# Graph neural network with attention over 6250 nodes and 200000 edges

A Trainium2 kernel in raw Bass, and a series of changes to it. Each change is traced through the code, then its result is given.

The kernel writes the edges into `records` and builds, 16 nodes at a time, a matrix of edge counts between nodes. On the fast path the sync engine loads the records of a window, Pool and the vector engine turn them into one-hot tiles, the tensor engine multiplies these into PSUM banks 0 to 3, and the scalar engine copies the result into one of two halves of `stage`. While one half fills, the other is stored to `counts`, and the tensor engine transposes it through banks 4 to 7 into `linked_sb`, which is stored to `linked`. A slower path serves graphs in which a group of eight nodes has more than `CAP` records, and the flag `fast` chooses between the two on every engine. Counting semaphores with initial credits order the engines, and `phase_end` makes all five meet between phases before the attention layers read the counts.

## The inputs

The reference program's inputs, by name, type and shape:

~~~text
x: float32 [6250, 64]
src: int32 [200000]
dst: int32 [200000]
edge_weight1: float32 [200000, 1]
L1_gnn_W1: float32 [64, 32]
L1_gnn_a_src1: float32 [32]
L1_gnn_a_dst1: float32 [32]
L1_gnn_b1: float32 [32]
L1_gnn_W2: float32 [32, 64]
L1_gnn_a_src2: float32 [64]
L1_gnn_a_dst2: float32 [64]
L1_gnn_b2: float32 [64]
L2_gnn_weight: float32 [64, 64]
L2_gnn_att: float32 [128]
L2_gnn_bias: float32 [64]
L3_gnn_W1: float32 [129, 128]
L3_gnn_b1: float32 [128]
L3_gnn_W2: float32 [257, 64]
L3_gnn_b2: float32 [64]
~~~

## The kernel

This version passes the check below. Parts that the changes do not touch are left out, as marked.

~~~python
import concourse.bass as bass
from concourse import mybir
from contextlib import ExitStack
N = 6250
E = 200000
D = 64
BLK = 128
NB = -(-N // BLK)
NP = NB * BLK
CHUNKS = 7
CB = NB // CHUNKS
CW = CB * BLK
HALF = CW // 2
NH = 2 * CHUNKS
GRP = 7
NGRP = NB // GRP
QW = HALF // 4
NQ = NP // QW
QC = CW // QW
WIN = 16
NWIN = NP // WIN
HT = 16
TILES = -(-E // (BLK * HT)) * HT
G = -(-TILES // BLK)
FULL = (E // BLK) // BLK
KEY = 64
A0 = 25
A1 = NB - A0
BQ = NWIN // 4
SUB = 8
SUBS = BLK // SUB
ST = 3
CAP = ST * BLK
PACK = 512
WS = 7
LN_EPS = 1e-5
DEN_EPS = 1e-16
NORM_EPS = 1e-12
SLOPE = 0.2
fp32 = mybir.dt.float32
fp16 = mybir.dt.float16
bf16 = mybir.dt.bfloat16
i32 = mybir.dt.int32
ALU = mybir.AluOpType
ACT = mybir.ActivationFunctionType
AX = mybir.AxisListType
def gnn_kernel(nc, ap, out):
    ctx = ExitStack()
    with ctx:
        def sb(name, shape, dt):
            return ctx.enter_context(nc.sbuf_tensor("sb_" + name, shape, dt))
        def sem(name):
            return ctx.enter_context(nc.semaphore(name))
        counts = nc.dram_tensor("counts", (NH + 1, BLK, NB, HALF), fp16, kind="Internal").ap()
        linked = nc.dram_tensor("linked", (NQ + 4, QW, NP), fp16, kind="Internal").ap()
        bounds_dram = nc.dram_tensor("bounds_dram", (2, NWIN), i32, kind="Internal").ap()
        records = nc.dram_tensor("records", (TILES * BLK + PACK, 2), fp32, kind="Internal").ap()
        starts_dram = nc.dram_tensor("starts_dram", (2 * NWIN,), i32, kind="Internal").ap()
        X = sb("X", [BLK, NB, D], fp32)
        ident = sb("ident", [BLK, BLK], fp32)
        ident16 = sb("ident16", [BLK, BLK], fp16)
        zero16 = sb("zero16", [BLK, BLK], fp16)
        iota_f = sb("iota_f", [BLK, BLK], fp32)
        iota_b = sb("iota_b", [BLK, BLK], fp16)
        zero_b = sb("zero_b", [BLK, 4 * NB], bf16)
        ones = sb("ones", [BLK, BLK], fp32)
# ... lines 67 to 70 left out
        deg = sb("deg", [BLK, NB], fp32)
        sub_rows = sb("sub_rows", [BLK, 2, SUBS], fp32)
        misfit = sb("misfit", [BLK, 4], fp32)
        ARENA = 184 * 1024
        arena = sb("arena", [BLK, ARENA // 4], fp32)
        def view(offset, shape, dt):
            size = 2 if dt in (fp16, bf16) else 4
            for s in shape[1:]:
                size *= s
            words = -(-size // 4)
            assert offset % 4 == 0 and offset + 4 * words <= ARENA, (offset, shape)
            v = arena[0:shape[0], offset // 4:offset // 4 + words]
            if dt != fp32:
                v = v.bitcast(dt)
            if len(shape) == 3:
                v = v[:, 0:shape[1] * shape[2]].rearrange("p (a b) -> p a b", a=shape[1])
            if len(shape) == 4:
                v = v[:, 0:shape[1] * shape[2] * shape[3]].rearrange("p (a b c) -> p a b c", a=shape[1], b=shape[2])
            return v, offset + 4 * words
        psum = ctx.enter_context(nc.psum_tensor("psum", [BLK, 8, 512], fp32))
        def banks(first, count):
            return psum[:, first:first + count, :].rearrange("p k n -> p (k n)")
        SL = 4
# ... lines 94 to 129 left out
        hl_max, o = view(o, [BQ, 8], fp32)
        hl_int, o = view(o, [BQ, 8], i32)
        assert o <= 2 * NB * HALF * 2
        ea_rest, o = view(0, [BLK, G * BLK], fp32)
        ea_part, o = view(o, [BLK, G * BLK], fp32)
        ea3, o = view(o, [BLK, 3, G * BLK], bf16)
        hist_b, o = view(o, [BLK, 2, G * BLK], bf16)
        hist_a, o = view(o, [BLK, 2, G * BLK], bf16)
        ints, _ = view(o, [BLK, 2, G * BLK], i32)
        hot_b, o = view(o, [BLK, 4, BLK * HT], bf16)
        hot_a, o = view(o, [BLK, 10, NB * HT], bf16)
        in_deg, o = view(o, [BLK, 1, NB], fp32)
        prefix, o = view(o, [BLK, 2, NB], fp32)
        sub_at, o = view(o, [SUBS, NB], i32)
        sub_num, o = view(o, [SUBS, NB], i32)
        sub_max, o = view(o, [SUBS, 2], fp32)
        misfit_top, o = view(o, [1, 1], fp32)
        assert o <= 2 * NB * HALF * 2
        phase_done = sem("phase_done")
        iotas_done = sem("iotas_done")
        pads_set = sem("pads_set")
        edges_in = sem("edges_in")
        x_in = sem("x_in")
        group_copied = sem("group_copied")
# ... lines 154 to 190 left out
        def phase_end(eng, k):
            eng.drain().then_inc(phase_done, 1)
            eng.wait_ge(phase_done, 5 * k)
        block = ctx.enter_context(nc.Block())
        halves16 = ident16[:].rearrange("p (t n) -> p t n", t=2)
        def ap1(v):
            return v.rearrange("p o n -> p (o n)")
        HIN, o = view(0, [BLK, NB, D], fp32)
# ... lines 199 to 202 left out
        HF, _ = view(at, [BLK, NB * (D + 1)], fp32)
# ... lines 204 to 210 left out
        US, _ = view(at, [BLK, NB, 2 * D], fp32)
        DE, _ = view(at - 4 * NP, [BLK, NB, 2], fp32)
# ... lines 213 to 219 left out
        TD = YE[:, 0, :]
        DET = YE[0:2, 1, :]
# ... lines 222 to 277 left out
        ROWS = CHUNKS * NB
        def load_counts(sp, L):
            with sp.Fori(0, CHUNKS) as c:
                for g in range(NGRP):
                    before = (0, -2, -1, 1, 2, 3, 4)[g]
                    sp.wait_ge(cnt_free, c * NGRP + (L * ROWS // GRP + 3 + before))
                    to = cnt[:, g % 3, :].rearrange("p (a t d) -> p a t d", a=GRP, t=2)
                    for t in range(2):
                        sp.dma_start(to[:, :, t, :], counts[bass.ds(c * 2 + (t + 1), 1), :, g * GRP:(g + 1) * GRP, :].rearrange("o b a d -> b (o a) d")
                                     ).then_inc(cnt_in[g], 16)
        def counts_of(g, j):
            return cnt[:, g % 3, j * CW:(j + 1) * CW]
        @block.sync
        def _(sp):
            sp.wait_ge(pads_set, 5)
            sp.dma_start(X[:, 0:NB - 1, :], ap['x'][0:(NB - 1) * BLK, :].rearrange("(a b) f -> b a f", b=BLK)).then_inc(x_in, 16)
            sp.dma_start(X[0:N - (NB - 1) * BLK, NB - 1, :], ap['x'][(NB - 1) * BLK:N, :]).then_inc(x_in, 16)
            whole = E // BLK - FULL * BLK
            for flat, to in ((ap['dst'], dst_i), (ap['src'], src_i), (ap['edge_weight1'].rearrange("e o -> (e o)"), raw[:, 4, :])):
# ... lines 297 to 309 left out
            for (_, _, w, a, d, _, wn, an, dn) in att:
                sp.dma_start(w[:], wn).then_inc(weights_in, 16)
                sp.dma_start(a[:], an.unsqueeze(1)).then_inc(weights_in, 16)
                sp.dma_start(d[:], dn.unsqueeze(1)).then_inc(weights_in, 16)
            sp.dma_start(W3a[:], ap['L3_gnn_W1'][0:BLK, :]).then_inc(weights_in, 16)
            sp.dma_start(W3b[0:1, :], ap['L3_gnn_b1'].unsqueeze(0)).then_inc(weights_in, 16)
            sp.dma_start(W3b[1:2, :], ap['L3_gnn_W1'][BLK:BLK + 1, :]).then_inc(weights_in, 16)
            sp.dma_start(W4[:], ap['L3_gnn_W2'][0:2 * BLK, :].rearrange("(t k) f -> k t f", t=2)).then_inc(weights_in, 16)
            for k in ('L1_gnn_b1', 'L1_gnn_b2', 'L2_gnn_bias', 'L3_gnn_b2'):
                sp.dma_start(row[k][:], ap[k].partition_broadcast(BLK)).then_inc(weights_in, 16)
            sp.dma_start(row['we2'][:], ap['L3_gnn_W2'][2 * BLK, :].partition_broadcast(BLK)).then_inc(weights_in, 16)
            sp.wait_ge(weights_in, 18 * 16)
            sp.wait_ge(x_in, 32)
            sp.wait_ge(record_ready, 1)
            rec3 = record.rearrange("p (g e) c -> p g (e c)", g=G)
            last_tiles = TILES - FULL * BLK
            sp.dma_start(records[0:FULL * BLK * BLK, :].rearrange("(g p e) c -> p g (e c)", p=BLK, e=BLK), rec3[:, 0:FULL, :]).then_inc(record_out, 16)
            sp.dma_start(records[FULL * BLK * BLK:TILES * BLK, :].rearrange("(p e) c -> p (e c)", e=BLK), rec3[0:last_tiles, FULL, :]).then_inc(record_out, 16)
            sp.wait_ge(record_out, 32)
            phase_end(sp, 1)
# ... lines 330 to 336 left out
            sp.wait_ge(starts_ready, 1)
            sp.dma_start(starts_dram.rearrange("(a j) -> j a", j=SUBS), sub_at[:], allow_slow_non_contiguous=True).then_inc(starts_out, 16)
            sp.wait_ge(starts_out, 16)
            sp.dma_start(starts[:, 0:2 * NWIN], starts_dram.rearrange("(o n) -> o n", o=1)).then_inc(starts_out, 16)
            sp.wait_ge(starts_out, 32)
            phase_end(sp, 3)
            fast = sp.value_load(starts[0:1, 2 * NWIN:2 * NWIN + 1], min_val=0, max_val=1)
            with sp.If(fast == 1):
                with sp.Fori(0, NWIN // WS) as i:
                    for s in range(WS):
                        sp.wait_ge(rel_ready, i * WS + s + 1)
                        packed = sp.value_load(starts[0:1, bass.ds(i * 2 * WS + 2 * s, 1)], min_val=0, max_val=(TILES * BLK - CAP) * PACK)
                        for k in range(2):
                            first = packed // PACK + packed % PACK if k else packed // PACK
                            sp.dma_start(rec[:, s, k, :], records[bass.ds(first, CAP), :].rearrange("(p t) c -> p (t c)", p=BLK)).then_inc(rec_in[s], 16)
            with sp.If(fast == 0):
                with sp.Fori(0, NH) as h:
                    sp.wait_ge(stage_ready, h + 2)
                    sp.dma_start(counts[bass.ds(h + 1, 1)].rearrange("o b a d -> b (o a d)"),
                                 ap1(stage[:, bass.ds(h % 2, 1), :])).then_inc(counts_out, 16)
                    with sp.Fori(0, 4) as q:
                        sp.wait_ge(linked_full, (h + 1) * 4 + q + 1)
                        sp.dma_start(linked[bass.ds(h * 4 + q + 4, 1)].rearrange("o d s -> d (o s)"),
                                     ap1(linked_sb[:, bass.ds(q % 2, 1), :])).then_inc(linked_out, 16)
                        sp.wait_ge(linked_out, (h * 4 + q + 1) * 16)
                        sp.sem_inc(linked_free, 1)
                    sp.wait_ge(counts_out, (h + 1) * 16)
                    sp.sem_inc(stage_free, 1)
            phase_end(sp, 4)
            phase_end(sp, 5)
            sp.sem_inc(cnt_free, 3)
            load_counts(sp, 0)
            phase_end(sp, 6)
# ... lines 370 to 392 left out
        def _(pool):
# ... lines 394 to 409 left out
            nc.gpsimd.memset(ones[:], 1.0)
            pool.drain().then_inc(iotas_done, 1)
            phase_end(pool, 1)
            phase_end(pool, 2)
            phase_end(pool, 3)
            nc.gpsimd.memset(stage[:, 1, :], 0.0)
            pool.drain().then_inc(stage_ready, 1)
            def self_loops(h):
                pool.wait_ge(stage_full, h + 1)
                odd = h % 2
                for k in range(3):
                    blk_at = (h // 2) * CB + odd * 4 + k
                    at = stage[:, bass.ds(odd, 1), bass.ds(blk_at * HALF + odd * (BLK // 2) + k * BLK, BLK)]
                    nc.gpsimd.tensor_tensor(ap1(at), ap1(at), ident16[:], ALU.add)
                at = stage[:, bass.ds(odd, 1), bass.ds(((h // 2) * CB + 3) * HALF + 3 * BLK - odd * 3 * BLK, BLK // 2)]
                nc.gpsimd.tensor_tensor(ap1(at), ap1(at), ap1(halves16[:, bass.ds(odd, 1), :]), ALU.add)
                pool.drain().then_inc(stage_ready, 1)
            fast = pool.value_load(starts[0:1, 2 * NWIN:2 * NWIN + 1], min_val=0, max_val=1)
            with pool.If(fast == 1):
                nc.gpsimd.iota(sub_iota[:], [[SUB * KEY, 2], [1, NB], [KEY, SUB]], base=0, channel_multiplier=0, allow_small_or_imprecise_dtypes=True)
                pool.drain()
                pool.sem_inc(rel_ready, WS)
                def keys_of(w, s, i, whole):
                    pool.wait_ge(rec_in[s], i * 128 + 32 * (whole + 1))
                    pool.wait_ge(keys_ready, w + 1)
                    both = rec[:, s, :, :].rearrange("p k (t c) -> p (k t) c", c=2)
                    nc.gpsimd.tensor_tensor(key_rel[:, s, :], both[:, :, 0], neg_key[:, bass.ds(w, 1)].broadcast_to([BLK, 2 * ST]), ALU.add)
                    nc.gpsimd.tensor_copy(src_rel[:, s, :], both[:, :, 1]).then_inc(rel_ready, 1)
                AHEAD = 4
                for k in range(AHEAD):
                    keys_of(k, k % WS, 0, k // WS)
                with pool.Fori(0, NH - 1) as h:
                    for k in range(AHEAD, 28 + AHEAD):
                        keys_of(h * 28 + k, k % WS, h, k // WS)
                    self_loops(h)
                for k in range((NH - 1) * 28 + AHEAD, NWIN):
                    keys_of(k, k % WS, 0, k // WS)
                self_loops(NH - 1)
            with pool.If(fast == 0):
                with pool.Fori(0, NH) as h:
                    self_loops(h)
            phase_end(pool, 4)
            for k in range(5, 24):
                phase_end(pool, k)
        @block.vector
        def _(dve):
            dve.wait_ge(iotas_done, 1)
            nc.vector.tensor_copy(iota_b[:], iota_f[:])
# ... lines 458 to 462 left out
            nc.vector.tensor_tensor(fold[:, 0:D], ident[:, 0:D], ident[:, D:2 * D], ALU.add)
            nc.vector.tensor_scalar(sub_rows[:, 1, :], iota_f[:, 0:SUBS], float(SUB), None, ALU.mult)
            dve.drain()
            nc.vector.tensor_scalar(sub_rows[:, 0, :], sub_rows[:, 1, :], part[:, 0:1], 0.0, ALU.subtract, ALU.is_gt)
# ... lines 467 to 562 left out
            while step < NB:
                nc.vector.tensor_copy(prefix[:, 1 - at, 0:step], prefix[:, at, 0:step])
                nc.vector.tensor_tensor(prefix[:, 1 - at, step:NB], prefix[:, at, step:NB], prefix[:, at, 0:NB - step], ALU.add)
                dve.drain()
                at, step = 1 - at, 2 * step
            assert at == 0
            dve.drain().then_inc(degrees_ready, 1)
            dve.wait_ge(starts_summed, 1)
            nc.vector.tensor_copy(sub_at[:], psum[0:SUBS, 2, 0:NB])
            nc.vector.tensor_copy(sub_num[:], psum[0:SUBS, 3, 0:NB])
            dve.drain()
            nc.vector.tensor_single_scalar(sub_at[:], sub_at[:], PACK.bit_length() - 1, ALU.arith_shift_left)
            dve.drain()
            nc.vector.tensor_tensor(sub_at[:], sub_at[:], sub_num[:], ALU.bitwise_or)
            dve.drain().then_inc(starts_ready, 1)
            nc.vector.memset(sub_max[:], 0.0)
            dve.drain()
            nc.vector.tensor_reduce(sub_max[:, 0:1], psum[0:SUBS, 3, 0:NB - 1], AX.X, ALU.max)
            real = -(-(N - (NB - 1) * BLK) // SUB)
            nc.vector.tensor_copy(sub_max[0:real, 1:2], psum[0:real, 3, NB - 1:NB])
            dve.drain()
            nc.vector.tensor_scalar(sub_max[:], sub_max[:], float(CAP), None, ALU.is_gt)
            dve.drain()
            nc.vector.tensor_tensor(misfit[0:SUBS, 1:2], sub_max[:, 0:1], sub_max[:, 1:2], ALU.add)
            dve.drain()
            nc.vector.tensor_tensor(misfit[:, 2:3], misfit[:, 0:1], misfit[:, 1:2], ALU.add)
# ... lines 589 to 595 left out
            phase_end(dve, 3)
            fast = dve.value_load(starts[0:1, 2 * NWIN:2 * NWIN + 1], min_val=0, max_val=1)
            with dve.If(fast == 1):
                dve.sem_inc(keys_ready, WS)
                with dve.Fori(0, NWIN // WS) as i:
                    for s in range(WS):
                        dve.wait_ge(rel_ready, i * WS + (s + WS + 1))
                        dve.wait_ge(turn_done, i * WS + s + 1)
                        nc.vector.tensor_tensor(sub_src[:, s], iota_t[:, :, 0:2 * ST],
                                                src_rel[:, s, :].unsqueeze(1).broadcast_to([BLK, BLK, 2 * ST]), ALU.is_equal)
                        for k in range(2):
                            for t in range(ST):
                                last = nc.vector.tensor_scalar(sub_key[:, s, k * ST + t, :], sub_iota[:, k, :],
                                                               key_rel[:, s, k * ST + t:k * ST + t + 1], None, ALU.is_equal)
                        last.then_inc(keys_ready, 1)
            with dve.If(fast == 0):
                visits = dve.alloc_register("dve_visits")
                dve.reg_mov(visits, 0)
                with dve.Fori(0, NWIN) as w:
                    lo = dve.value_load(bounds[0:1, bass.ds(w + NWIN, 1)], min_val=0, max_val=TILES // 2 - 1)
                    hi = dve.value_load(bounds[0:1, bass.ds(w, 1)], min_val=1, max_val=TILES // 2)
                    with dve.Fori(lo, hi) as i:
                        v = dve.snap(visits)
                        dve.wait_ge(slot_free, v + 1)
                        for t in range(2):
                            nc.vector.tensor_scalar(ap1(hot_key[:, bass.ds(v % SL, 1), t * NB * WIN:(t + 1) * NB * WIN]),
                                                    key_iota.rearrange("p a d -> p (a d)"), key_t[:, bass.ds(i * 2 + t, 1)],
                                                    neg_key[:, bass.ds(w, 1)], ALU.subtract, ALU.is_equal)
                            last = nc.vector.tensor_scalar(ap1(hot_src[:, bass.ds(v % SL, 1), t * BLK:(t + 1) * BLK]), iota_b[:],
                                                    srcb_t[:, bass.ds(i * 2 + t, 1)], None, ALU.is_equal)
                        last.then_inc(keys_ready, 1)
                        dve.reg_add(visits, visits, 1)
            phase_end(dve, 4)
            def root(k):
                dve.drain().then_inc(root_in, 1)
                dve.wait_ge(root_out, k)
                nc.vector.reciprocal(stat[1][:], stat[1][:])
                dve.drain()
            def per_node(v, width=D):
                return v[:].unsqueeze(2).broadcast_to([BLK, NB, width])
            def per_feature(v, width=D):
                return v[:].unsqueeze(1).broadcast_to([BLK, NB, width])
# ... lines 638 to 654 left out
            def split_features():
                nc.vector.tensor_copy(H12[:, :, 0:D], HIN[:])
                nc.vector.memset(H3[:, :, D:D + 1], 1.0)
                dve.drain()
                nc.vector.tensor_tensor(XC[:], HIN[:], H12[:, :, 0:D], ALU.subtract)
                dve.drain()
                nc.vector.tensor_copy(H12[:, :, D:2 * D], XC[:])
                dve.drain()
                nc.vector.tensor_tensor(H3[:, :, 0:D], XC[:], H12[:, :, D:2 * D], ALU.subtract)
            def count_sums(n):
                with dve.Fori(0, CHUNKS) as c:
                    dve.wait_ge(agg_done, c + (n + 1))
                    nc.vector.tensor_copy(TB[0:D + 1, :].rearrange("p (t d) -> p t d", t=2), psum[0:D + 1, 2:4, 0:HALF]).then_inc(agg_kept, 1)
                    dve.wait_ge(agg_turned, c + (n + 1))
            AGG3 = AGG[:, 0:NB * (D + 1)].rearrange("p (a f) -> p a f", a=NB)
# ... lines 670 to 690 left out
            for l, (ki, fo, W, a_src, a_dst, a_rows, _, _, _) in enumerate(att):
# ... lines 692 to 726 left out
                with dve.Fori(0, NH) as h:
# ... lines 728 to 730 left out
                    dve.drain().then_inc(diag_ready, 1)
                    dve.wait_ge(diag_spread, h + (l * NH + 1))
                phase_end(dve, 9 + 4 * l)
                def exponent(r, c):
                    if r >= 4:
                        dve.wait_ge(p_ready, c * NB + (l * ROWS + r - 3))
                    nc.vector.scalar_tensor_tensor(YE[:, r % 4, :], ROW1[:, bass.ds(c * CW, CW)], sj8[:, r:r + 1],
                                                   ROW2[:, bass.ds(c * CW, CW)], ALU.add, ALU.max).then_inc(y_ready, 1)
# ... lines 739 to 755 left out
                XO = XC[:, :, 0:fo]
# ... lines 757 to 836 left out
        def _(pe):
# ... lines 838 to 852 left out
            for k in range(2):
                nc.tensor.matmul(psum[:, k, 0:4 * NB], zero_b[:, 0:BLK], zero_b[:, 0:4 * NB], start=True, stop=False, skip_group_check=True)
            with pe.Fori(0, TILES // HT // 2) as i:
                for s in range(2):
                    pe.wait_ge(hist_ready, i * 2 + s + 1)
# ... lines 858 to 865 left out
            last.then_inc(hist_done, 1)
            pe.wait_ge(degrees_ready, 1)
            nc.tensor.matmul(psum[0:SUBS, 2, 0:NB], sub_rows[:, 0, :], in_deg[:, 0, :], start=True, stop=False)
            nc.tensor.matmul(psum[0:SUBS, 2, 0:NB], ones[:, 0:SUBS], prefix[:, 0, :], start=False, stop=True)
            nc.tensor.matmul(psum[0:SUBS, 3, 0:NB], sub_rows[:, 1, :], in_deg[:, 0, :], start=True, stop=True).then_inc(starts_summed, 1)
            pe.wait_ge(misfit_ready, 1)
            nc.tensor.matmul(psum[0:1, 4, 0:BLK], misfit[:, 2:3], ident[:], start=True, stop=True).then_inc(misfit_turned, 1)
            phase_end(pe, 3)
            fast = pe.value_load(starts[0:1, 2 * NWIN:2 * NWIN + 1], min_val=0, max_val=1)
            with pe.If(fast == 1):
                pe.sem_inc(window_free, 2)
                pe.sem_inc(turned_kept, 2)
                pe.sem_inc(turn_done, WS)
                def turn_part(slot, q, r, n):
                    pe.wait_ge(turned_kept, n + 1)
                    to = banks(4 + 2 * (r % 2), 2)[0:QW, :]
                    for j in range(GRP):
                        last = nc.tensor.matmul(to[:, j * BLK:(j + 1) * BLK],
                                                ap1(stage[:, bass.ds(slot, 1), bass.ds(q * QW + ((r % GRP) * GRP + j) * HALF, QW)]),
                                                ident16[:], start=True, stop=True)
                    last.then_inc(turn_done, 1)
                with pe.Fori(0, NH) as h:
                    with pe.Fori(0, 2) as i:
                        for k in range(2 * GRP):
                            w = h * 28 + i * 14 + k
                            s = k % WS
                            pe.wait_ge(keys_ready, w + (WS + 1))
                            pe.wait_ge(window_free, w + 1)
                            for half in range(2):
                                for t in range(ST):
                                    last = nc.tensor.matmul(psum[:, k % 2 * 2 + half, 0:NB * SUB], sub_src[:, s, :, half * ST + t],
                                                            sub_key[:, s, half * ST + t, :], start=t == 0, stop=t == ST - 1)
                            last.then_inc(window_done, 1)
                            if k == 0:
                                pe.wait_ge(stage_ready, h + 1)
                            turn_part((h + 1) % 2, i * 2 + k // GRP, k, w)
                pe.wait_ge(stage_ready, NH + 1)
                with pe.Fori(0, 2) as i:
                    for k in range(2 * GRP):
                        turn_part((NH - 1) % 2, i * 2 + k // GRP, k, i * 14 + (NWIN + k))
            with pe.If(fast == 0):
                pe.sem_inc(slot_free, SL)
                pe.wait_ge(stage_ready, 1)
                pe.sem_inc(window_free, 2)
                pe.sem_inc(turned_kept, 1)
                visits = pe.alloc_register("pe_visits")
                pe.reg_mov(visits, 0)
                def turn(slot, q, r, n):
                    pe.wait_ge(turned_kept, n + 1)
                    for j in range(GRP):
                        last = nc.tensor.matmul(banks(4, 2)[0:QW, j * BLK:(j + 1) * BLK],
                                                ap1(stage[:, bass.ds(slot, 1), bass.ds((r * GRP + j) * HALF + q * QW, QW)]),
                                                ident16[:], start=True, stop=True)
                    last.then_inc(turned, 1)
                with pe.Fori(0, NH) as h:
                    with pe.Fori(0, 4) as q:
                        with pe.Fori(0, GRP) as r:
                            w = h * 28 + q * 7 + r
                            lo = pe.value_load(bounds[0:1, bass.ds(w + NWIN, 1)], min_val=0, max_val=TILES // 2 - 1)
                            hi = pe.value_load(bounds[0:1, bass.ds(w, 1)], min_val=1, max_val=TILES // 2)
                            pe.wait_ge(window_free, w + 1)
                            buf = (q + r) % 2
                            def bank(k, n0, n1, buf=buf):
                                return ap1(psum[:, bass.ds(buf * 2 + k, 1), n0:n1])
# ... lines 930 to 977 left out
            for l, (ki, fo, W, a_src, a_dst, a_rows, _, _, _) in enumerate(att):
# ... lines 979 to 1001 left out
                with pe.Fori(0, NH) as h:
                    pe.wait_ge(diag_ready, h + (l * NH + 1))
                    pe.wait_ge(diag_kept, h + (l * NH + 1))
                    nc.tensor.matmul(psum[:, 0, 0:HALF], ones[0:QW, :], TA[0:QW, 0:HALF], start=True, stop=True)
                    nc.tensor.matmul(psum[:, 1, 0:HALF], ones[0:QW, :], TB[0:QW, 0:HALF], start=True, stop=True).then_inc(diag_spread, 1)
                phase_end(pe, 9 + 4 * l)
                if l == 0:
# ... lines 1009 to 1052 left out
        def _(act):
            phase_end(act, 1)
            with act.Fori(0, G) as g:
                nc.scalar.copy(grp[:], raw[:, :, bass.ds(g * BLK, BLK)]).then_inc(group_copied, 1)
                act.wait_ge(group_turned, g + 1)
                nc.scalar.copy(et[:, :, bass.ds(g * BLK, BLK)], psum[:, 0, :].rearrange("p (k n) -> p k n", k=4)).then_inc(group_kept, 1)
                nc.scalar.copy(ea_rest[:, bass.ds(g * BLK, BLK)], psum[:, 1, 0:BLK]).then_inc(group_kept, 1)
            phase_end(act, 2)
            phase_end(act, 3)
            PIECE = NB // 4 * HALF
            fast = act.value_load(starts[0:1, 2 * NWIN:2 * NWIN + 1], min_val=0, max_val=1)
            with act.If(fast == 1):
                act.sem_inc(counts_stored, 80)
                for q in range(2):
                    act.sem_inc(linked_stored[q], 16)
                def keep_part(q, r, n):
                    act.wait_ge(turn_done, n + (WS + 1))
                    nc.scalar.activation(linked_sb[:, q, r * CW:(r + 1) * CW], banks(4 + 2 * ((q + r) % 2), 2)[0:QW, 0:CW],
                                         ACT.Sign).then_inc(turned_kept, 1)
                def store_linked(q, at):
                    act.drain()
                    act.dma_start(linked[bass.ds(at, 1)].rearrange("o d s -> d (o s)"), linked_sb[:, q, :]).then_inc(linked_stored[q], 16)
                with act.Fori(0, NH) as h:
                    act.wait_ge(counts_stored, (h + 1) * 80)
                    act.wait_ge(stage_ready, h + 1)
                    rest = ap1(stage[:, bass.ds((h + 1) % 2, 1), 4 * PIECE:])
                    act.dma_start(counts[bass.ds(h, 1)].rearrange("o b a d -> b (o a d)")[:, 4 * PIECE:], rest).then_inc(counts_stored, 16)
                    to = ap1(stage[:, bass.ds(h % 2, 1), :]).rearrange("p (a d) -> p a d", a=NB)
                    with act.Fori(0, 2) as i:
                        for q in range(2):
                            act.dma_start(counts[bass.ds(h, 1)].rearrange("o b a d -> b (o a d)")[:, bass.ds(i * 2 * PIECE + q * PIECE, PIECE)],
                                          ap1(stage[:, bass.ds((h + 1) % 2, 1), bass.ds(i * 2 * PIECE + q * PIECE, PIECE)])).then_inc(counts_stored, 16)
                            act.wait_ge(linked_stored[q], (h * 2 + i + 1) * 16)
                            for r in range(GRP):
                                k = q * GRP + r
                                w = h * 28 + i * 14 + k
                                act.wait_ge(window_done, w + 1)
                                at = to[:, :, bass.ds(i * 14 * WIN + k * WIN, WIN)].rearrange("p a (k d) -> p k a d", k=2)
                                nc.scalar.copy(at, psum[:, k % 2 * 2:k % 2 * 2 + 2, 0:NB * SUB].rearrange("p k (a d) -> p k a d", a=NB)
                                               ).then_inc(window_free, 1)
                                keep_part(q, r, w)
                            store_linked(q, h * 4 + i * 2 + q)
                    act.drain().then_inc(stage_full, 1)
                act.wait_ge(stage_ready, NH + 1)
                act.dma_start(counts[NH].rearrange("b a d -> b (a d)"), stage[:, (NH - 1) % 2, :]).then_inc(counts_stored, 16)
                with act.Fori(0, 2) as i:
                    for q in range(2):
                        act.wait_ge(linked_stored[q], (i + (2 * NH + 1)) * 16)
                        for r in range(GRP):
                            keep_part(q, r, i * 14 + (NWIN + q * GRP + r))
                        store_linked(q, i * 2 + (NH * 4 + q))
                act.wait_ge(counts_stored, (NH + 1) * 80 + 16)
                for q in range(2):
                    act.wait_ge(linked_stored[q], (2 * NH + 3) * 16)
            with act.If(fast == 0):
                act.sem_inc(stage_free, 2)
                act.sem_inc(linked_free, 6)
                with act.Fori(0, NH) as h:
                    act.wait_ge(stage_free, h + 1)
                    with act.Fori(0, 4) as q:
                        act.wait_ge(linked_free, h * 4 + q + 1)
                        with act.Fori(0, GRP) as r:
                            w = h * 28 + q * 7 + r
                            act.wait_ge(window_done, w + 1)
                            buf = (q + r) % 2
                            to = ap1(stage[:, bass.ds(h % 2, 1), :]).rearrange("p (a d) -> p a d", a=NB)
                            to = to[:, :, bass.ds((q * 7 + r) * WIN, WIN)]
                            nc.scalar.copy(to[:, 0:A0, :], ap1(psum[:, bass.ds(buf * 2, 1), 0:A0 * WIN]).rearrange("p (a d) -> p a d", a=A0))
                            nc.scalar.copy(to[:, A0:NB, :], ap1(psum[:, bass.ds(buf * 2 + 1, 1), 0:A1 * WIN]).rearrange("p (a d) -> p a d", a=A1)
                                           ).then_inc(window_free, 1)
                            act.wait_ge(turned, w + 1)
# ... lines 1124 to 1127 left out
                with act.Fori(0, 4) as q:
                    act.wait_ge(linked_free, NH * 4 + q + 1)
                    with act.Fori(0, GRP) as r:
                        act.wait_ge(turned, NWIN + q * 7 + r + 1)
# ... lines 1132 to 1135 left out
            def root(k):
                act.wait_ge(root_in, k)
                nc.scalar.activation(stat[1][:], stat[2][:], ACT.Sqrt).then_inc(root_out, 1)
            def count_sums(n):
                with act.Fori(0, CHUNKS) as c:
                    act.wait_ge(agg_done, c + (n + 1))
                    nc.scalar.copy(TA[:].rearrange("p (t d) -> p t d", t=2), psum[:, 0:2, 0:HALF]).then_inc(agg_kept, 1)
                    act.wait_ge(agg_turned, c + (n + 1))
                    nc.scalar.copy(AGG[:, bass.ds(c * CB * (D + 1), CB * (D + 1))], psum[:, 4, 0:CB * (D + 1)])
# ... lines 1145 to 1151 left out
            for l, (ki, fo, W, a_src, a_dst, a_rows, _, _, _) in enumerate(att):
                act.wait_ge(input_ready, l + 1)
                with act.Fori(0, CHUNKS) as c:
# ... lines 1155 to 1158 left out
                    act.wait_ge(feats_done, c + n)
                    nc.scalar.copy(YE[0:fo, 0, :].rearrange("p (t d) -> p t d", t=2), psum[0:fo, 3:5, 0:HALF]).then_inc(feats_kept, 1)
                    act.wait_ge(scores_kept, c + n)
                phase_end(act, 7 + 4 * l)
# ... lines 1163 to 1165 left out
                with act.Fori(0, NH) as h:
                    act.wait_ge(diag_spread, h + (l * NH + 1))
                    nc.scalar.copy(ROW1[:, bass.ds(h * HALF, HALF)], psum[:, 0, 0:HALF])
                    nc.scalar.copy(ROW2[:, bass.ds(h * HALF, HALF)], psum[:, 1, 0:HALF]).then_inc(diag_kept, 1)
                phase_end(act, 9 + 4 * l)
                with act.Fori(0, CHUNKS) as c:
# ... lines 1172 to 1174 left out
                    act.wait_ge(agg_done, c + (CHUNKS + l * CHUNKS + 1))
                    nc.scalar.copy(TA[0:fo + 1, :].rearrange("p (t d) -> p t d", t=2), psum[0:fo + 1, 0:2, 0:HALF]).then_inc(agg_kept, 1)
                    act.wait_ge(agg_turned, c + (CHUNKS + l * CHUNKS + 1))
                    nc.scalar.copy(AGG[:, bass.ds(c * CB * (fo + 1), CB * (fo + 1))], psum[:, 4, 0:CB * (fo + 1)])
# ... lines 1179 to 1206 left out
_INS = ['x', 'src', 'dst', 'edge_weight1', 'L1_gnn_W1', 'L1_gnn_a_src1', 'L1_gnn_a_dst1', 'L1_gnn_b1', 'L1_gnn_W2',
        'L1_gnn_a_src2', 'L1_gnn_a_dst2', 'L1_gnn_b2', 'L2_gnn_weight', 'L2_gnn_att', 'L2_gnn_bias', 'L3_gnn_W1',
        'L3_gnn_b1', 'L3_gnn_W2', 'L3_gnn_b2']
def kernel(**inputs):
# ... lines 1211 to 1216 left out
    for name in _INS:
        a = _np.ascontiguousarray(inputs[name])
        arrays["in_" + name] = a
        aps[name] = nc.dram_tensor("in_" + name, a.shape, _mybir.dt.from_np(a.dtype), kind="ExternalInput").ap()
    out = nc.dram_tensor("out_0", (N, D), _mybir.dt.from_np(_np.dtype("float32")), kind="ExternalOutput").ap()
# ... lines 1222 to 1225 left out
~~~

## The check

Each version is built for the chip and then run in the instruction-level simulator with its race detector on. The run must end, and the outputs must be finite and agree with the reference within bounds. A version can fail by a data race (a PSUM bank conflict among them), a semaphore race, a deadlock, NaN or inf, wrong values, a read of memory that it has not written, or a refusal by the build. The simulator fills memory that was never written with NaN and refuses most reads of bytes that still belong to an earlier tile.

## Change 1, to the kernel above

~~~diff
--- before.py
+++ after.py
@@ -31,7 +31,6 @@
 SUBS = BLK // SUB
 ST = 3
 CAP = ST * BLK
-PACK = 512
 WS = 7
 LN_EPS = 1e-5
 DEN_EPS = 1e-16
@@ -54,7 +53,7 @@
         counts = nc.dram_tensor("counts", (NH + 1, BLK, NB, HALF), fp16, kind="Internal").ap()
         linked = nc.dram_tensor("linked", (NQ + 4, QW, NP), fp16, kind="Internal").ap()
         bounds_dram = nc.dram_tensor("bounds_dram", (2, NWIN), i32, kind="Internal").ap()
-        records = nc.dram_tensor("records", (TILES * BLK + PACK, 2), fp32, kind="Internal").ap()
+        records = nc.dram_tensor("records", (TILES * BLK, 2), fp32, kind="Internal").ap()
         starts_dram = nc.dram_tensor("starts_dram", (2 * NWIN,), i32, kind="Internal").ap()
         X = sb("X", [BLK, NB, D], fp32)
         ident = sb("ident", [BLK, BLK], fp32)
@@ -141,7 +140,6 @@
         in_deg, o = view(o, [BLK, 1, NB], fp32)
         prefix, o = view(o, [BLK, 2, NB], fp32)
         sub_at, o = view(o, [SUBS, NB], i32)
-        sub_num, o = view(o, [SUBS, NB], i32)
         sub_max, o = view(o, [SUBS, 2], fp32)
         misfit_top, o = view(o, [1, 1], fp32)
         assert o <= 2 * NB * HALF * 2
@@ -345,9 +343,8 @@
                 with sp.Fori(0, NWIN // WS) as i:
                     for s in range(WS):
                         sp.wait_ge(rel_ready, i * WS + s + 1)
-                        packed = sp.value_load(starts[0:1, bass.ds(i * 2 * WS + 2 * s, 1)], min_val=0, max_val=(TILES * BLK - CAP) * PACK)
                         for k in range(2):
-                            first = packed // PACK + packed % PACK if k else packed // PACK
+                            first = sp.value_load(starts[0:1, bass.ds(i * 2 * WS + (2 * s + k), 1)], min_val=0, max_val=TILES * BLK - CAP)
                             sp.dma_start(rec[:, s, k, :], records[bass.ds(first, CAP), :].rearrange("(p t) c -> p (t c)", p=BLK)).then_inc(rec_in[s], 16)
             with sp.If(fast == 0):
                 with sp.Fori(0, NH) as h:
@@ -569,11 +566,6 @@
             dve.drain().then_inc(degrees_ready, 1)
             dve.wait_ge(starts_summed, 1)
             nc.vector.tensor_copy(sub_at[:], psum[0:SUBS, 2, 0:NB])
-            nc.vector.tensor_copy(sub_num[:], psum[0:SUBS, 3, 0:NB])
-            dve.drain()
-            nc.vector.tensor_single_scalar(sub_at[:], sub_at[:], PACK.bit_length() - 1, ALU.arith_shift_left)
-            dve.drain()
-            nc.vector.tensor_tensor(sub_at[:], sub_at[:], sub_num[:], ALU.bitwise_or)
             dve.drain().then_inc(starts_ready, 1)
             nc.vector.memset(sub_max[:], 0.0)
             dve.drain()
@@ -1059,10 +1051,9 @@
                 nc.scalar.copy(ea_rest[:, bass.ds(g * BLK, BLK)], psum[:, 1, 0:BLK]).then_inc(group_kept, 1)
             phase_end(act, 2)
             phase_end(act, 3)
-            PIECE = NB // 4 * HALF
             fast = act.value_load(starts[0:1, 2 * NWIN:2 * NWIN + 1], min_val=0, max_val=1)
             with act.If(fast == 1):
-                act.sem_inc(counts_stored, 80)
+                act.sem_inc(counts_stored, 16)
                 for q in range(2):
                     act.sem_inc(linked_stored[q], 16)
                 def keep_part(q, r, n):
@@ -1073,15 +1064,13 @@
                     act.drain()
                     act.dma_start(linked[bass.ds(at, 1)].rearrange("o d s -> d (o s)"), linked_sb[:, q, :]).then_inc(linked_stored[q], 16)
                 with act.Fori(0, NH) as h:
-                    act.wait_ge(counts_stored, (h + 1) * 80)
+                    act.wait_ge(counts_stored, (h + 1) * 16)
                     act.wait_ge(stage_ready, h + 1)
-                    rest = ap1(stage[:, bass.ds((h + 1) % 2, 1), 4 * PIECE:])
-                    act.dma_start(counts[bass.ds(h, 1)].rearrange("o b a d -> b (o a d)")[:, 4 * PIECE:], rest).then_inc(counts_stored, 16)
+                    act.dma_start(counts[bass.ds(h, 1)].rearrange("o b a d -> b (o a d)"),
+                                  ap1(stage[:, bass.ds((h + 1) % 2, 1), :])).then_inc(counts_stored, 16)
                     to = ap1(stage[:, bass.ds(h % 2, 1), :]).rearrange("p (a d) -> p a d", a=NB)
                     with act.Fori(0, 2) as i:
                         for q in range(2):
-                            act.dma_start(counts[bass.ds(h, 1)].rearrange("o b a d -> b (o a d)")[:, bass.ds(i * 2 * PIECE + q * PIECE, PIECE)],
-                                          ap1(stage[:, bass.ds((h + 1) % 2, 1), bass.ds(i * 2 * PIECE + q * PIECE, PIECE)])).then_inc(counts_stored, 16)
                             act.wait_ge(linked_stored[q], (h * 2 + i + 1) * 16)
                             for r in range(GRP):
                                 k = q * GRP + r
@@ -1101,7 +1090,7 @@
                         for r in range(GRP):
                             keep_part(q, r, i * 14 + (NWIN + q * GRP + r))
                         store_linked(q, i * 2 + (NH * 4 + q))
-                act.wait_ge(counts_stored, (NH + 1) * 80 + 16)
+                act.wait_ge(counts_stored, (NH + 2) * 16)
                 for q in range(2):
                     act.wait_ge(linked_stored[q], (2 * NH + 3) * 16)
             with act.If(fast == 0):
~~~

The change stops packing each start with its count, loading both starts of a window separately from `starts`, drops the `records` padding, and stores each half of `counts` with one DMA instead of five, with `counts_stored` rescaled. Two things are to be checked: whether every loaded `first` keeps its `CAP` rows inside the shortened `records`, and whether each `counts_stored` wait still covers the store reading the `stage` half about to be overwritten.

Window w loads `starts` at `i * 2 * WS + (2 * s + k)`, which is 2w + k and runs from 0 to 783, all 784 entries. The entry of group 2w + 1 is already the number of edges in front of that group, the sum that the packed form rebuilt from a start and a count. It is at most `E`, 200000, and the load declares at most `TILES * BLK - CAP`, 200704 - 384 = 200320. A slice of 384 rows then ends by row 200704, the new length of `records`. The 512 extra rows served only sums above the declared start.

The credit is 16 and each half issues one store of 16. At half h at most 16 + 16h can have arrived, and the wait asks for exactly `(h + 1) * 16`, so all h earlier stores are complete. The one issued in half h - 1 read `stage` half h % 2, which half h now writes. After the loop the total is 240, the store of `counts[NH]` makes it 256, and `(NH + 2) * 16` is 256, so every store is covered.

Verdict: it passes the check.

Result: the version passed the check.

## Change 2, on top of change 1

~~~diff
--- before.py
+++ after.py
@@ -1051,9 +1051,10 @@
                 nc.scalar.copy(ea_rest[:, bass.ds(g * BLK, BLK)], psum[:, 1, 0:BLK]).then_inc(group_kept, 1)
             phase_end(act, 2)
             phase_end(act, 3)
+            PIECE = NB // 4 * HALF
             fast = act.value_load(starts[0:1, 2 * NWIN:2 * NWIN + 1], min_val=0, max_val=1)
             with act.If(fast == 1):
-                act.sem_inc(counts_stored, 16)
+                act.sem_inc(counts_stored, 80)
                 for q in range(2):
                     act.sem_inc(linked_stored[q], 16)
                 def keep_part(q, r, n):
~~~

The change raises the initial credit that the scalar engine adds to `counts_stored` from 16 to 80 and defines `PIECE`, which nothing then uses. Two things are to be checked: whether the wait for `(h + 1) * 16` implies that the previous store has finished reading the `stage` half about to be rewritten, and whether the closing wait for `(NH + 2) * 16` implies that all of `counts` has landed.

At half h at most 80 + 16h can have arrived against a wait for 16h + 16, so 64 may be missing and this wait alone does not cover the store of half h - 1. That store is issued before the four `store_linked` calls of its half, on the same scalar queue. `linked_stored[0]` keeps its credit of 16, so its wait at i = 1 of half h - 1 needs the linked store of i = 0 complete.

The `counts` store has 128 rows and the linked one 112, both multiples of 16, so each runs on all 16 DMA engines. The Trainium skill, "DMA: Bandwidth & Descriptors", states that an engine's semaphore increment lands only after every earlier write of that engine. The `counts` store has therefore landed, and finished reading, before half h writes `stage`.

At the close 320 can arrive and 256 is asked. The store of `counts[NH]` precedes the last four linked stores, and the two waits for `(2 * NH + 3) * 16`, 496, equal credit plus 30 stores on each semaphore. Their full counts place all of `counts` in memory.

Verdict: it passes the check.

Result: the version passed the check.

## Change 3, on top of change 1

~~~diff
--- before.py
+++ after.py
@@ -422,7 +422,7 @@
                 nc.gpsimd.tensor_tensor(ap1(at), ap1(at), ap1(halves16[:, bass.ds(odd, 1), :]), ALU.add)
                 pool.drain().then_inc(stage_ready, 1)
             fast = pool.value_load(starts[0:1, 2 * NWIN:2 * NWIN + 1], min_val=0, max_val=1)
-            with pool.If(fast == 1):
+            with pool.Fori(0, fast):
                 nc.gpsimd.iota(sub_iota[:], [[SUB * KEY, 2], [1, NB], [KEY, SUB]], base=0, channel_multiplier=0, allow_small_or_imprecise_dtypes=True)
                 pool.drain()
                 pool.sem_inc(rel_ready, WS)
@@ -442,7 +442,7 @@
                 for k in range((NH - 1) * 28 + AHEAD, NWIN):
                     keys_of(k, k % WS, 0, k // WS)
                 self_loops(NH - 1)
-            with pool.If(fast == 0):
+            with pool.Fori(fast, 1):
                 with pool.Fori(0, NH) as h:
                     self_loops(h)
             phase_end(pool, 4)
~~~

The change replaces the Pool engine's two `If` blocks on `fast` with loops, `Fori(0, fast)` around the fast path and `Fori(fast, 1)` around the fallback. Two things are to be checked: whether a loop whose register bounds are equal skips its body, so that `self_loops` adds to `stage` once per half, and whether the nested loops and slices built from `h` still build and address correctly inside the added loop.

The 200000 edges give each group of eight nodes some 256 records against a `CAP` of 384, so `fast` is 1 and `Fori(0, fast)` runs its body once. `Fori(fast, 1)` starts at 1 with an end of 1. A `Fori` tests its bound at the branch back, after the body, so the fallback body runs too, and `self_loops` is called for all 14 halves a second time.

The first pass ends with `stage_ready` at 1 + 14 = 15. That releases the scalar engine's store of `counts[NH]`, which reads `stage[:, (NH - 1) % 2, :]`, half 1. `stage_full` already stands at 14, so `pool.wait_ge(stage_full, h + 1)` stops nothing. `self_loops(0)` alters half 0, which no one reads any more. `self_loops(1)` then adds `ident16` into half 1 while that store may still be reading it.

The nesting and the slices from `h` address what they did before; they are what points `odd` at half 1. Pool itself has no wait on `counts_stored`, and nothing else orders its add after that store. The write to `stage` races with the store's read.

Verdict: it fails with a data race.

Result: the version failed with a data race.

~~~text
RaceCondition: Single-core race (core 0)
WRITE(sb_arena) without proper synchronization with prior op READ(sb_arena) that updates counts_stored to 256, but this WRITE only waited on counts_stored >= 240. The prior op is SDMA packets on HWDGE queue of Activation (qActDynamicHW) engines 0,1,2,3,4,5,6,7,8,9,10,11,12,13,14,15 (#70 on engine 0).
Prior Instruction I-8871 : ACT DMACopy wait:S[stage_ready]>=15 out=[dt.float16@counts_set+39337984:[[21952, 128], [1, 21952]]] in=[dt.float16@sb_arena_set+21952:[[94208, 128], [1, 21952]]] queue=qActDynamicHW mode=Copy oob_is_err=True cce_op=AluOpType.bypass single_packet=False ant_dge_precooked=True  update:S[counts_stored]+=16
[cut]
~~~

## Change 4, on top of change 1

~~~diff
--- before.py
+++ after.py
@@ -600,7 +600,7 @@
                                 last = nc.vector.tensor_scalar(sub_key[:, s, k * ST + t, :], sub_iota[:, k, :],
                                                                key_rel[:, s, k * ST + t:k * ST + t + 1], None, ALU.is_equal)
                         last.then_inc(keys_ready, 1)
-            with dve.If(fast == 0):
+            with dve.Fori(fast, 1):
                 visits = dve.alloc_register("dve_visits")
                 dve.reg_mov(visits, 0)
                 with dve.Fori(0, NWIN) as w:
~~~

The change replaces the vector engine's `If(fast == 0)` around the fallback with the loop `Fori(fast, 1)`, leaving the fast path under its `If`. Two things are to be checked: whether the loop runs no iteration when `fast` is 1, so that nothing waits on `slot_free`, and whether the `visits` register and the two inner loops still fit the engine's registers and keep their values one loop deeper.

Some 256 records fall on each group of eight nodes against a `CAP` of 384, so `fast` is 1. `dve.Fori(fast, 1)` then starts at 1 with an end of 1. A `Fori` tests its bound at the branch back, after the body, so equal bounds still give one trip. The vector engine finishes the fast path under its `If` and goes on into the fallback.

The registers do not decide. `reg_mov` sets `visits` to 0 inside the added loop, the loops over `w` and `i` start as they did, and the first visit reads v = 0 and waits for `slot_free` 1.

The initial credit of `slot_free` is `pe.sem_inc(slot_free, SL)`, inside `pe.If(fast == 0)`. The tensor engine skips that block, so the semaphore stays at 0 and the vector engine stops at `dve.wait_ge(slot_free, v + 1)`. It never reaches `phase_end(dve, 4)`. The other four engines add their drains, which brings `phase_done` from 15 to 19, and each waits for 5 * 4 = 20. The missing one belongs to the vector engine, which waits for a tensor engine that has gone past.

Verdict: it deadlocks.

Result: the version deadlocked.

~~~text
DeadlockException: Deadlock detected!
simulate(): machine quiescent with 5 timeline(s) still parked — deadlock:
  The program has branches, so an instruction said to be still to come may never run.
  Core 0: DVE is stuck at I-10314 (FusedRegOps, just before kernel.py:613): slot_free (Sem116) is 0 and must be >= 1. PE I-6376 (EventSemaphore) would have added 4, but PE has gone past it and it hasn't run.
  Core 0: ACT is stuck at I-9115 (EventSemaphore, just before kernel.py:1127): phase_done (Sem100) is 19 and must be >= 20. PL I-1973 (Drain) would add 1, but PL is stuck at it; 95 more instructions would add to it.
  Core 0: SP is stuck at I-511 (Drain): phase_done (Sem100) is 19 and must be >= 20. PL I-1973 (Drain) would add 1, but PL is stuck at it; 95 more instructions would add to it.
[cut]
~~~

## Change 5, on top of change 1

~~~diff
--- before.py
+++ after.py
@@ -864,7 +864,7 @@
             nc.tensor.matmul(psum[0:1, 4, 0:BLK], misfit[:, 2:3], ident[:], start=True, stop=True).then_inc(misfit_turned, 1)
             phase_end(pe, 3)
             fast = pe.value_load(starts[0:1, 2 * NWIN:2 * NWIN + 1], min_val=0, max_val=1)
-            with pe.If(fast == 1):
+            with pe.Fori(0, fast):
                 pe.sem_inc(window_free, 2)
                 pe.sem_inc(turned_kept, 2)
                 pe.sem_inc(turn_done, WS)
@@ -895,7 +895,7 @@
                 with pe.Fori(0, 2) as i:
                     for k in range(2 * GRP):
                         turn_part((NH - 1) % 2, i * 2 + k // GRP, k, i * 14 + (NWIN + k))
-            with pe.If(fast == 0):
+            with pe.Fori(fast, 1):
                 pe.sem_inc(slot_free, SL)
                 pe.wait_ge(stage_ready, 1)
                 pe.sem_inc(window_free, 2)
~~~

The change replaces the tensor engine's two `If` blocks on `fast` with the loops `Fori(0, fast)` and `Fori(fast, 1)`. Two things are to be checked: whether exactly one body runs for either value of `fast`, so that the credits to `window_free` and `turned_kept` are given once, and whether the added nesting leaves enough registers for the loop counters, `visits` and the slices of `stage` and `psum`.

With `fast` 1, `Fori(0, fast)` runs once. Its last `turn_part` has n = 419 and waits for `turned_kept` 420, of which 2 are credit, so only parts 0 to 417 are known to be kept. Part 418, with q = 1 and r = 5, is read by the scalar engine's `keep_part` from `banks(4, 2)`.

`Fori(fast, 1)` then has equal bounds. A `Fori` tests its bound at the branch back, after the body, so the fallback runs as well. It credits `window_free` and `turned_kept` again and starts its waits from the bottom: `stage_ready` 1 against 15, `window_free` w + 1 from 1. The credit of 1 to `turned_kept` fits a first `turn` with n = 0, and its wait for 1 passed long ago. That `turn` writes `banks(4, 2)[0:QW, ...]`, bank 4 first, with part 418 possibly still being read.

Registers are not at issue, and one more counter changes no value of `w`. By the Trainium skill, "PSUM — Partial Sum Buffer", two engines on one bank and quadrant at once collide, and no wait orders these two.

Verdict: it fails with a data race.

Result: the version failed with a data race.

~~~text
PsumBankConflict: PSUM bank conflict (core 0): PE WRITE(psum) and the earlier Activation READ(psum) both use PSUM bank 4, partitions 0-31, and nothing orders them: the earlier instruction is Activation instruction #924 and engine PE is only synchronized with Activation instructions through #923. Two engines may not access one 2048-byte PSUM bank within the same 32-partition quadrant at the same time, reads included and whether or not their bytes overlap (here partitions 0-111 on Activation and 0-111 on PE): the bank is one single-ported RAM per partition and the hardware does not arbitrate. On trn2 the NEFF runs to completion and NRT reports TRAINIUM_NC_ERROR_TYPE_PSUM_COLLISION (NRT_EXEC_COMPLETED_WITH_ERR, code 1004), a colliding read can return corrupted data and a colliding Activation or DVE write is mostly dropped; measured for every pairing of a PE write, an Activation read or write and a DVE read or write in one block, clean across quadrants and across banks. Order the two with a semaphore wait, or put them on different banks. (neuron-cc's scheduler fences such pairs, in a pass concourse does not run; Tile serializes the accesses to each PSUM bank.)
[cut]
~~~

## Change 6, to the kernel above

~~~diff
--- before.py
+++ after.py
@@ -1101,7 +1101,7 @@
                         for r in range(GRP):
                             keep_part(q, r, i * 14 + (NWIN + q * GRP + r))
                         store_linked(q, i * 2 + (NH * 4 + q))
-                act.wait_ge(counts_stored, (NH + 1) * 80 + 16)
+                act.wait_ge(counts_stored, (NH + 2) * 16)
                 for q in range(2):
                     act.wait_ge(linked_stored[q], (2 * NH + 3) * 16)
             with act.If(fast == 0):
~~~

The change lowers the scalar engine's closing wait on `counts_stored` from `(NH + 1) * 80 + 16` to `(NH + 2) * 16`, with the credit of 80 and the five stores per half unchanged. Two things are to be checked: whether the last stores into `counts` have landed before `load_counts` reads them, and whether those stores have finished reading `stage` before a later phase reuses its bytes.

The head of half 13 waits for `(h + 1) * 80`, 1120, so the closing wait for 256 passes at once and holds nothing. As far as this semaphore shows, still in flight may be that half's five stores and the one of `counts[NH]`. Behind them the same scalar queue issues four more linked stores, two for each q. `linked_stored[q]` receives a credit of 16, 28 stores in the loop and 2 after it: 31 * 16 = 496, exactly `(2 * NH + 3) * 16`.

Linked stores have 112 rows and `counts` stores 128, both multiples of 16, so all run on 16 DMA engines. The Trainium skill, "DMA: Bandwidth & Descriptors", states that each engine's increment lands only after that engine's earlier writes. Full linked counts therefore mean that `counts` has landed before `phase_end(act, 4)`, and `load_counts` starts after `phase_end(sp, 5)`.

A store that has landed has read its source. Every later phase waits for `phase_done` 20, which includes the scalar engine's arrival after those waits. Inside the loop 80 + 80h can arrive against `(h + 1) * 80`, so each reuse of a `stage` half stays exact.

Verdict: it passes the check.

Result: the version passed the check.

## Change 7, to the kernel above

~~~diff
--- before.py
+++ after.py
@@ -872,7 +872,7 @@
             nc.tensor.matmul(psum[0:1, 4, 0:BLK], misfit[:, 2:3], ident[:], start=True, stop=True).then_inc(misfit_turned, 1)
             phase_end(pe, 3)
             fast = pe.value_load(starts[0:1, 2 * NWIN:2 * NWIN + 1], min_val=0, max_val=1)
-            with pe.If(fast == 1):
+            with pe.Fori(0, fast):
                 pe.sem_inc(window_free, 2)
                 pe.sem_inc(turned_kept, 2)
                 pe.sem_inc(turn_done, WS)
@@ -903,7 +903,7 @@
                 with pe.Fori(0, 2) as i:
                     for k in range(2 * GRP):
                         turn_part((NH - 1) % 2, i * 2 + k // GRP, k, i * 14 + (NWIN + k))
-            with pe.If(fast == 0):
+            with pe.Fori(fast, 1):
                 pe.sem_inc(slot_free, SL)
                 pe.wait_ge(stage_ready, 1)
                 pe.sem_inc(window_free, 2)
~~~

The change turns the tensor engine's two `If` blocks on `fast` into loops, `Fori(0, fast)` for the fast path and `Fori(fast, 1)` for the fallback. Two things are to be checked: whether the engine's registers suffice for the deeper nests, including `visits`, `lo` and `hi`, and whether the body not selected by `fast` is skipped entirely, so that no wait on `stage_ready` or credit to `window_free` is repeated.

The added loops give each path one more counter. `w` is still `h * 28 + q * 7 + r`, `visits` is still set to 0 by `reg_mov`, and `lo` and `hi` are loaded anew for each window, so the depth alters no index.

`Fori(fast, 1)` with `fast` 1 has equal bounds, but a `Fori` tests its bound at the branch back, after the body. Once the fast body is done, the fallback body therefore runs too. `stage_ready` is 15 against a wait for 1, `window_free` takes a second credit of 2, and its waits for w + 1 begin again at 1.

The fast body ended with `turn_part` number 419 waiting for `turned_kept` 420. Credit supplies 2, so the tensor engine knows parts 0 to 417 to be kept and nothing of part 418, which `keep_part(1, 5, ...)` reads from bank 4. The fallback's credit of 1 fits a first `turn` with n = 0, so its wait on `turned_kept` asks for 1 and passes. Its matmul writes bank 4 on partitions 0 to 111, the partitions the scalar engine may still be reading, with no wait between the two.

Verdict: it fails with a data race.

Result: the version failed with a data race.

~~~text
PsumBankConflict: PSUM bank conflict (core 0): PE WRITE(psum) and the earlier Activation READ(psum) both use PSUM bank 4, partitions 0-31, and nothing orders them: the earlier instruction is Activation instruction #980 and engine PE is only synchronized with Activation instructions through #979. Two engines may not access one 2048-byte PSUM bank within the same 32-partition quadrant at the same time, reads included and whether or not their bytes overlap (here partitions 0-111 on Activation and 0-111 on PE): the bank is one single-ported RAM per partition and the hardware does not arbitrate. On trn2 the NEFF runs to completion and NRT reports TRAINIUM_NC_ERROR_TYPE_PSUM_COLLISION (NRT_EXEC_COMPLETED_WITH_ERR, code 1004), a colliding read can return corrupted data and a colliding Activation or DVE write is mostly dropped; measured for every pairing of a PE write, an Activation read or write and a DVE read or write in one block, clean across quadrants and across banks. Order the two with a semaphore wait, or put them on different banks. (neuron-cc's scheduler fences such pairs, in a pass concourse does not run; Tile serializes the accesses to each PSUM bank.)
[cut]
~~~
